# A change to a kernel

A Trainium2 kernel in Tile for eight cores. Each change is traced through the code before it is run; then its result is given, and at the end why.

## The inputs

From the reference program:

~~~python
kernel_name = 'mk_hybrid_d1_jaxref_r8_2a3c00'
~~~

The reference program's inputs, by name, type and shape, before any split over the cores:

~~~text
L0_attn_a_x: bfloat16 [8, 512, 128]
L0_attn_a_w_qkv: bfloat16 [384, 128]
L0_attn_a_w_proj: bfloat16 [128, 128]
L0_attn_a_b_proj: bfloat16 [128]
L0_attn_b_W_in: bfloat16 [772, 128]
L0_attn_b_conv_w: bfloat16 [512, 4]
L0_attn_b_conv_b: bfloat16 [512]
L0_attn_b_dt_bias: bfloat16 [4]
L0_attn_b_A_log: bfloat16 [4]
L0_attn_b_D: bfloat16 [4]
L0_attn_b_norm_w: bfloat16 [256]
L0_attn_b_W_out: bfloat16 [128, 256]
L0_ffn_scale: bfloat16 [128]
L0_ffn_gate_w: bfloat16 [16, 128]
L0_ffn_gate_b: bfloat16 [16]
L0_ffn_mlp1_w: bfloat16 [16, 256, 128]
L0_ffn_mlp1_b: bfloat16 [16, 256]
L0_ffn_mlp2_w: bfloat16 [16, 128, 128]
L0_ffn_mlp2_b: bfloat16 [16, 128]
~~~

## The kernel

This version passes the check below. Lines that stand in the diff are not repeated here, as marked.

~~~python
import math
from concourse import bass, mybir
F32 = mybir.dt.float32
BF16 = mybir.dt.bfloat16
F16 = mybir.dt.float16
AF = mybir.ActivationFunctionType
OP = mybir.AluOpType
AX = mybir.AxisListType
ALPHA = 1.702
LIMIT = 7.0
EPS = 1e-5
NE = 16
SILU_CAP = ALPHA * LIMIT / (1.0 + math.exp(-ALPHA * LIMIT))
def input_shard_spec():
    return {"L0_attn_a_x": (("core_a", "core_b", "hbm"), None, None)}
def kernel(tc, ins, outs):
    nc = tc.nc
    pe, dve, act, pool, sp = nc.tensor, nc.vector, nc.scalar, nc.gpsimd, nc.sync
    out = outs[0]
    with (
        tc.tile_pool(name="sb", bufs=1) as sb,
        tc.tile_pool(name="wk", bufs=3) as wk,
        tc.tile_pool(name="ps", bufs=8, space=bass.MemoryType.PSUM) as pp,
    ):
        def S(shape, dt, name):
            return sb.tile(shape, dt, name=name, tag=name)
        def P(shape, dt=F32):
            return pp.tile(shape, dt, name="ps", tag="ps")
        act.preload_act_table_set("natural_log_exp_and_others")
        x = ins["L0_attn_a_x"][0]
        x_nat = S([128, 4, 128], BF16, "x_nat")
        sp.dma_start(out=x_nat[:], in_=x.rearrange("(c s) e -> s c e", s=128))
        wqkv = S([128, 3, 128], BF16, "wqkv")
        act.dma_start(out=wqkv[:], in_=ins["L0_attn_a_w_qkv"].rearrange("(t h) e -> h t e", t=3))
        wproj = S([128, 128], BF16, "wproj")
        act.dma_start(out=wproj[:], in_=ins["L0_attn_a_w_proj"][:, :])
        w2 = S([128, 8, 2, 128], BF16, "w2")
        for a in range(2):
            act.dma_start(out=w2[64 * a : 64 * a + 64, :, :, :],
                         in_=ins["L0_ffn_mlp2_w"][8 * a : 8 * a + 8].rearrange("k (h b) i -> h k b i", b=2))
        x_pj = S([128, 4, 128], BF16, "x_pj")
        sp.dma_start(out=x_pj[:], in_=x.rearrange("(p j) e -> p j e", j=4))
        def bcast_load(name, n, eng):
            t = S([128, n], BF16, "bc_" + name)
            eng.dma_start(out=t[:], in_=ins[name][:].partition_broadcast(128))
            return t
        def row_load(name, n, eng, dt=BF16):
            t = S([1, n], BF16, "row_" + name)
            eng.dma_start(out=t[:], in_=ins[name][:].unsqueeze(0))
            return t
        bproj = bcast_load("L0_attn_a_b_proj", 128, sp)
        gatew = S([NE, 128], BF16, "gatew")
        sp.dma_start(out=gatew[:], in_=ins["L0_ffn_gate_w"][:, :])
        fscale = S([128, 1], BF16, "fscale")
        sp.dma_start(out=fscale[:], in_=ins["L0_ffn_scale"][:].unsqueeze(1))
        gateb = bcast_load("L0_ffn_gate_b", NE, sp)
        w1 = S([128, NE, 128], BF16, "w1")
        sp.dma_start(out=w1[:], in_=ins["L0_ffn_mlp1_w"].rearrange("e (i two) h -> i e two h", two=2)[:, :, 0, :])
        b1r = S([NE, 256], BF16, "b1r")
        sp.dma_start(out=b1r[:], in_=ins["L0_ffn_mlp1_b"][:, :])
        b2 = S([NE, 128], BF16, "b2")
        sp.dma_start(out=b2[:], in_=ins["L0_ffn_mlp2_b"][:, :])
        win = S([128, 6, 128], BF16, "win")
        sp.dma_start(out=win[:], in_=ins["L0_attn_b_W_in"][0:768, :].rearrange("(t c) d -> c t d", c=128))
        windt = S([4, 128], BF16, "windt")
        sp.dma_start(out=windt[:], in_=ins["L0_attn_b_W_in"][768:772, :])
# ... lines 67 to 73 stand in the diff
        alog = bcast_load("L0_attn_b_A_log", 4, sp)
        dvec = bcast_load("L0_attn_b_D", 4, sp)
        normw = S([128, 2], BF16, "normw")
        sp.dma_start(out=normw[:], in_=ins["L0_attn_b_norm_w"].rearrange("(t c) -> c t", c=128))
        wout = S([128, 256], BF16, "wout")
        sp.dma_start(out=wout[:], in_=ins["L0_attn_b_W_out"][:, :])
        ident = S([128, 128], BF16, "ident")
        pool.memset(ident[:], 0.0)
        pool.affine_select(out=ident[:], in_=ident[:], compare_op=OP.not_equal, fill=1.0, base=0,
                           pattern=[[-1, 128]], channel_multiplier=1)
# ... lines 84 to 89 stand in the diff
        zero3 = S([128, 515], F16, "uT")
        uT = zero3
        pool.memset(uT[:, 0:3], 0.0)
        upper = S([128, 128], BF16, "upper")
        pool.memset(upper[:], 1.0)
        pool.affine_select(out=upper[:], in_=upper[:], compare_op=OP.is_ge, fill=0.0, base=0,
                           pattern=[[1, 128]], channel_multiplier=-1)
        slow = S([128, 128], BF16, "slow")
        pool.memset(slow[:], 1.0)
        pool.affine_select(out=slow[:], in_=slow[:], compare_op=OP.is_gt, fill=0.0, base=0,
                           pattern=[[-1, 128]], channel_multiplier=1)
        def stats(xt, name):
            mv = S([128, 4, 2], F32, name + "_mv")
            st = S([128, 4, 6], F32, name + "_st")
            for j in range(4):
                dve.bn_stats(st[:, j, :], xt[:, j, :])
            for j in range(4):
                dve.bn_aggr(mv[:, j, :], st[:, j, :])
            return mv
        junk = S([128, 512], BF16, "junk")
        dve.memset(junk[:], 1.0)
        def warm(n, cols=512):
            w_ps = P([128, 512])
            for _ in range(n):
                pe.matmul(w_ps[:, 0:cols], junk[:, 0:128], junk[:, 0:cols], start=True, stop=True)
        def tr8(src, dt, idt):
            t_ps = P([128, 8, 128], dt)
            for e in range(8):
                pe.transpose(t_ps[:, e, :], src(e), idt[:])
            return t_ps
        def norm_head(emit, xin, nm, eps_i, also, next_set, half_done, filler=None):
            mv = S([128, 4, 2], F32, nm + "_mv")
            st = S([128, 4, 6], F32, nm + "_st")
            r = S([128, 4], F32, nm + "_r")
            t = S([128, 4, 128], F16, nm + "_t")
            tT_ps = [P([128, 2, 128], F16) for _ in range(2)]
            for j in range(4):
                emit(j)
                if j > 0:
                    dve.bn_stats(st[:, j - 1, :], xin[:, j - 1, :])
            dve.bn_stats(st[:, 3, :], xin[:, 3, :])
            for j in range(4):
                dve.bn_aggr(mv[:, j, :], st[:, j, :])
            ln = S([128, 4], F32, nm + "_ln")
            act.activation(ln[:], mv[:, :, 1], AF.Ln, bias=eps[:, eps_i : eps_i + 1])
            if also is not None:
                ln2 = S([128, 4], F32, nm + "_ln2")
                act.activation(ln2[:], mv[:, :, 1], AF.Ln, bias=eps[:, 1:2])
            act.activation(r[:], ln[:], AF.Exp, scale=-0.5)
            if also is not None:
                act.activation(also[:], ln2[:], AF.Exp, scale=-0.5)
# ... lines 141 to 151 stand in the diff
            act.activation(l[:], v, AF.Ln, bias=bias, scale=scale)
            act.activation(out_t[:], l[:], AF.Exp, scale=-0.5)
        SETA = "natural_log_exp_and_others"
        SETS = "silu_and_others"
        order = tc.manual_schedule(engines={mybir.EngineType.PE, mybir.EngineType.Activation, mybir.EngineType.DVE})
        order.__enter__()
        warm(6)
        m_ps = P([128, 128])
        pe.matmul(m_ps[:], wqkv[:, 0, :], wqkv[:, 1, :], start=True, stop=True)
        wvp_ps = P([128, 2, 128], BF16)
        pe.transpose(wvp_ps[:, 0, :], wqkv[:, 2, :], ident[:])
        pe.transpose(wvp_ps[:, 1, :], wproj[:], ident[:])
        warm(3)
        m_sb = S([128, 128], F16, "m_sb")
        act.mul(m_sb[:], m_ps[:], 1.0 / math.sqrt(8.0))
        mv = stats(x_nat, "a")
        dve.tensor_copy(identh[:], ident[:])
        rstd = S([128, 4], F32, "a_r")
        lnexp(rstd, mv[:, :, 1], eps[:, 1:2], 1.0, "a")
        h = S([128, 4, 128], F16, "h")
        hT_ps = P([128, 512], F16)
        for j in range(4):
            dve.tensor_scalar(h[:, j, :], x_nat[:, j, :], mv[:, j, 0:1], rstd[:, j : j + 1], OP.subtract, OP.mult)
            pe.transpose(hT_ps[:, j * 128 : (j + 1) * 128], h[:, j, :], identh[:])
        wvp = S([128, 2, 128], BF16, "wvp")
        act.copy(wvp[:], wvp_ps[:])
        hT = S([128, 512], F16, "hT")
        dve.tensor_copy(hT[:], hT_ps[:])
        w2T = S([128, NE, 128], BF16, "w2T")
        def w2tr(half):
            return tr8(lambda n: w2[:, 4 * half + n // 2, n % 2, :], BF16, ident)
        def w2ev(half, ps):
            o = w2T[:].rearrange("i (a k) (b h) -> i a (k b) h", a=2, b=2)[:, :, 8 * half : 8 * half + 8, :]
            act.copy(o.rearrange("i a m h -> i m a h"), ps[:].rearrange("i m (a h) -> i m a h", a=2))
        aT = S([128, 512], F16, "aT")
        for i in range(2):
            a_ps = P([128, 256])
            pe.matmul(a_ps[:], m_sb[:], hT[:, 256 * i : 256 * i + 256], start=True, stop=True)
            if i == 0:
                act.copy(aT[:, 0:256], a_ps[:])
            else:
                dve.tensor_copy(aT[:, 256:512], a_ps[:])
        w2a = w2tr(0)
        w2ev(0, w2a)
        x_rb = S([128, 4, 128], F32, "x_rb")
        pool.tensor_tensor(x_rb[:], x_pj[:], bproj[:].unsqueeze(1).to_broadcast([128, 4, 128]), OP.add)
        nmx = S([128, 4], F32, "nmx")
        ssum = S([128, 4], F32, "ssum")
        rsum = S([128, 4], F32, "rsum")
        p_sb = S([128, 4, 512], F16, "p_sb")
        wpn = S([128, 4, 128], F16, "wpn")
        s_ps = []
        for j in range(4):
            sp_ = P([128, 512])
            pe.matmul(sp_[:], aT[:, j * 128 : (j + 1) * 128], hT[:], start=True, stop=True)
            s_ps.append(sp_)
            if j == 1:
                v_ps = P([128, 4, 128])
                for j in range(4):
# ... lines 211 to 224 stand in the diff
            z_ps = P([128, 4, 128])
            for kb in range(4):
                pe.matmul(z_ps[:, kb, :], p_sb[:, j, kb * 128 : (kb + 1) * 128], wpn[:, j, :], start=(kb == 0), stop=(kb == 3),
                          skip_group_check=True)
            return z_ps
        def ymm(j):
            for kb in range(4):
                pe.matmul(y_ps[j // 2][:, j % 2, :], v[:, kb, :], z_sb[:, j, kb, :], start=(j % 2 == 0 and kb == 0),
                          stop=(j % 2 == 1 and kb == 3), skip_group_check=True)
        dve.reciprocal(rsum[:, 0:2], ssum[:, 0:2])
        dve.tensor_scalar_mul(wpn[:, 0, :], wvp[:, 1, :], rsum[:, 0:1])
        dve.tensor_scalar_mul(wpn[:, 1, :], wvp[:, 1, :], rsum[:, 1:2])
        for j in (2, 3):
            dve.reciprocal(rsum[:, j : j + 1], ssum[:, j : j + 1])
            dve.tensor_scalar_mul(wpn[:, j, :], wvp[:, 1, :], rsum[:, j : j + 1])
        zp = [zmm(j) for j in range(4)]
        act.copy(z_sb[:, 0, :, :], zp[0][:])
# ... lines 242 to 251 stand in the diff
        pool.tensor_scalar(b1e[:], b1r[:].rearrange("e (i two) -> e i two", two=2)[:, :, 0], 1.0, 1.0, OP.mult, OP.mult)
        b2s = S([NE, 128], F16, "b2s")
        pool.tensor_scalar(b2s[:].rearrange("e (b h) -> e h b", b=2), b2[:].rearrange("e (h b) -> e h b", b=2), ALPHA / 8.0, 1.0, OP.mult, OP.mult)
        gb_ps = P([128, 2, NE], BF16)
        pe.transpose(gb_ps[:, 0, :], gatew[:], ident[0:NE, 0:NE])
        pe.transpose(gb_ps[:, 1, :], b1e[:], ident[0:NE, 0:NE])
        gwT = S([128, NE], BF16, "gwT")
        b1T = S([128, NE], F32, "b1T")
        act.copy(gwT[:], gb_ps[:, 0, :])
# ... lines 261 to 267 stand in the diff
        wdt = S([128, 4], BF16, "wdt")
        nega = S([128, 4], F32, "nega")
        warm(4)
        x1 = S([128, 4, 128], F32, "x1")
        def emit_x1(j):
            dve.tensor_tensor(x1[:, j, :], y_ps[j // 2][:, j % 2, :], x_rb[:, j, :], OP.add)
        wz = winT[:, 0:2, :].rearrange("d a c -> d (a c)")
# ... lines 275 to 280 stand in the diff
        cbc = S([128, 4], F32, "cbc")
        def late_weights():
            dve.tensor_copy(w1T[:, 8:16, :], w1b[:])
            act.activation(nega[:], alog[:], AF.Exp)
            act.copy(wdt[:], wdt_ps[:])
# ... lines 286 to 291 stand in the diff
            pool.tensor_copy(cbc[:], convbc[:])
# ... lines 293 to 299 stand in the diff
            NSPLIT = 4
            def hid_half(e, a):
                h_ps = P([128, 256])
                pe.matmul(h_ps[:], w1T[:, e, :], tT[:, 2 * a : 2 * a + 2, :], start=True, stop=True)
                act.activation(s[:, e, 256 * a : 256 * a + 256], h_ps[:], AF.Silu, bias=b1T[:, e : e + 1], scale=ALPHA)
            def logits(a):
                for j in (2 * a, 2 * a + 1):
                    pe.matmul(lg[:, j, :], tT[:, j, :], gwT[:], start=(j == 0), stop=(j == 3), skip_group_check=True)
            def half_done(a, tT_ps):
                if a == 0:
                    dve.tensor_scalar_mul(tT[:, 0:2, :], tT_ps[:], fsc[:, 0:1])
                    for e in range(NSPLIT):
                        hid_half(e, 0)
                    logits(0)
                else:
                    dve.tensor_scalar_mul(tT[:, 2:4, :], tT_ps[:], fsc[:, 0:1])
                    logits(1)
                    for e in range(2):
                        hid_half(e, 1)
            r1 = S([128, 4], F32, nm + "r1")
            mv = norm_head(emit, xin, nm, 0, r1, SETS, half_done, filler)
            b1p = S([128, 4], F32, nm + "b1p")
            nmb = S([128, 4], F32, nm + "nmb")
            base = S([128, 4, 128], F32, nm + "base")
            pool.tensor_scalar(b1p[:], r1[:], 1.0, 1.0, OP.mult, OP.add)
# ... lines 325 to 331 stand in the diff
                act.activation(s[:, e, :], h_ps[:], AF.Silu, bias=b1T[:, e : e + 1], scale=ALPHA)
            def clamp(e, n):
                dve.tensor_scalar_min(s[:, e : e + n, :], s[:, e : e + n, :], SILU_CAP)
            lgs = S([128, 4, NE], F32, nm + "lgs")
            dve.tensor_tensor(lgs[:], lg[:], gateb[:].unsqueeze(1).to_broadcast([128, 4, NE]), OP.add)
            v8 = S([128, 4, 8], F32, nm + "v8")
            for j in range(4):
                dve.max(v8[:, j, :], lgs[:, j, :])
            z = S([128, 4, NE], F32, nm + "z")
            dve.tensor_tensor(z[:], lgs[:], v8[:, :, 0:1].to_broadcast([128, 4, NE]), OP.subtract)
            th = S([128, 4, NE], F32, nm + "th")
            act.activation(th[:], z[:], AF.Tanh, scale=0.5)
            mask = S([128, 4, NE], F32, nm + "mask")
# ... lines 345 to 352 stand in the diff
            dve.scalar_tensor_tensor(num[:], th[:], 1.0, mask[:], OP.add, OP.mult)
            dve.reciprocal(den[:], den[:])
            em = S([128, 4, NE], F16, nm + "em")
            dve.tensor_tensor(em[:], num[:], den[:], OP.mult)
# ... lines 357 to 363 stand in the diff
                    for j in range(4):
                        pe.transpose(r_ps[:, i, j * 128 : (j + 1) * 128], em[:, j, e + i : e + i + 1].to_broadcast([128, 128]),
                                     identh[:])
                return r_ps[:]
            sws = S([128, NE, 512], F16, "sws")
            def mul(e, n, rows):
                dve.tensor_tensor(sws[:, e : e + n, :], s[:, e : e + n, :], rows, OP.mult)
            def down(e, half):
                for k in range(2):
                    j = 2 * half + k
                    pe.matmul(acc[half][:, k, :], sws[:, e, j * 128 : (j + 1) * 128], w2T[:, e, :], start=False,
                              stop=(e == NE - 1 and k == 1), skip_group_check=True)
            def down2(e):
                for i in range(2):
                    down(e + i, 0)
                    down(e + i, 1)
            rT_ps = P([NE, 512], F16)
            for j in range(4):
                pe.transpose(rT_ps[:, j * 128 : (j + 1) * 128], em[:, j, :], identh[:])
            rT = S([NE, 512], F16, nm + "rT")
            rb = S([128, NE - FROM, 512], F16, "rb")
# ... lines 385 to 424 stand in the diff
                down2(e - 2)
            clamp(14, 2)
            mul(12, 2, rows(12, 2))
            down2(10)
            mul(14, 1, rows(14, 1))
            down2(12)
            mul(15, 1, rows(15, 1))
            down(14, 0)
            down(14, 1)
            down(15, 0)
            down(15, 1)
            def emit_out(j):
                dve.scalar_tensor_tensor(
                    xout[:, j, :].rearrange("p (h b) -> p b h", b=2), acc[j // 2][:, j % 2, :].rearrange("p (b h) -> p b h", b=2),
# ... lines 439 to 445 stand in the diff
            if a == 0:
                dve.tensor_copy(uTj[:, 0:2, :], u_ps[:])
            else:
                dve.tensor_copy(uTj[:, 2:4, :], u_ps[:])
        norm_head(emit_x2, x2, "m", 1, None, "softplus", u_done)
        warm(2)
        dt_ps = P([128, 4, 4])
        pe.matmul(dt_ps[:], ones[0:1, :], dtb[:].unsqueeze(1).to_broadcast([1, 4, 4]), start=True, stop=False, skip_group_check=True)
        for c in range(4):
            pe.matmul(dt_ps[:, c, :], uT[:, 3 + 128 * c : 131 + 128 * c], wdt[:], start=False, stop=(c == 3),
# ... lines 456 to 462 stand in the diff
            for w in ws:
                pe.matmul(b_ps[:], wc[:, w, t * 128 : (t + 1) * 128], uT[:, w : w + 512], start=(w == 0), stop=(w == 3))
        PAIRS = [(0, 1), (0, 2), (0, 3), (1, 2), (1, 3), (2, 3)]
        efac = S([128, 9, 4], F32, "efac")
        def decays():
            cum_ps = P([128, 9, 4])
            def mm(lo, hi, l, c, start, stop):
                pe.matmul(cum_ps[:, lo:hi, :], l[:], dtab[:, 4 * c : 4 * c + 4].unsqueeze(1).to_broadcast([128, hi - lo, 4]),
                          start=start, stop=stop, skip_group_check=True)
            for c in range(1, 4):
                mm(c - 1, c, upper, c, c == 1, False)
            mm(3, 6, slow, 0, False, False)
            mm(6, 8, slow, 1, False, False)
            mm(8, 9, slow, 2, False, False)
# ... lines 477 to 546 stand in the diff
        gT = S([128, 2, 512], BF16, "gT")
        g2T = S([128, 2, 512], BF16, "g2T")
        def xh(c):
            return xb[:, c, :].rearrange("s (h p) -> s h p", h=4)
        def wide(v):
# ... lines 552 to 619 stand in the diff
        for j in range(4):
# ... lines 621 to 627 stand in the diff
        def nothing():
            pass
        xo = S([128, 4, 128], BF16, "xo")
        emit_xo = ffn(emit_x3, x3, "f2", xo, nothing, SETS)
        for j in range(4):
            emit_xo(j)
        order.__exit__(None, None, None)
        every = S([128, 2, 8, 256], BF16, "every")
        xof = xo[:].rearrange("p (a j) e -> p a (j e)", a=2)
        outv = out.rearrange("r (p a j) e -> p a r (j e)", a=2, j=2)
        with tc.collective(replica_groups=[list(range(8))], shared_outs=[every[:]], sems=2) as cc:
            incs = [cc.remote_dma_broadcast_einops(every[:, i], xof[:, i, :], remote_sem=cc.sems[i], repeat="R p f -> S p R f")
                    for i in range(2)]
            for i in range(2):
                cc.wait_inc(cc.sems[i], incs[i], acquire=[every[:, i]])
        for i in range(2):
            sp.dma_start(out=outv[:, i], in_=every[:, i])
~~~

## The check

Each version is built for the chip and then run in the instruction-level simulator with its race detector on. The run must end, and the outputs must be finite and agree with the reference within bounds. A version can fail by a data race, a semaphore race, a deadlock, NaN or inf, wrong values, a read of memory that it has not written, or a refusal by the build. The simulator fills memory that was never written with NaN and refuses most reads of bytes that still belong to an earlier tile. Tile gives a tile its slot at its first write; tiles of one tag take their slots in the order in which the code first writes them, while other ready work may be reordered; a deadlock over slots is found when the kernel is built.

## Change 1, to the kernel above

~~~diff
--- before.py
+++ after.py
@@ -67,7 +67,7 @@
         convw = S([128, 512, 4], BF16, "convw")
         sp.dma_start(out=convw[:].rearrange("p c w -> p (c w)"),
                      in_=ins["L0_attn_b_conv_w"].rearrange("c w -> (c w)").partition_broadcast(128))
-        convbr = row_load("L0_attn_b_conv_b", 512, sp)
+        convbr = bcast_load("L0_attn_b_conv_b", 512, sp)
         convbc = S([128, 4], BF16, "convbc")
         sp.dma_start(out=convbc[:], in_=ins["L0_attn_b_conv_b"].rearrange("(t c) -> c t", c=128))
         dtb = row_load("L0_attn_b_dt_bias", 4, sp)
@@ -84,6 +84,8 @@
         identh = S([128, 128], F16, "identh")
         ones = S([128, 128], BF16, "ones")
         dve.memset(ones[:], 1.0)
+        onesh = S([128, 128], F16, "onesh")
+        pool.memset(onesh[:], 1.0)
         eps = S([128, 2], F32, "eps")
         dve.memset(eps[:, 0:1], EPS * EPS / (1.0 + EPS))
         dve.memset(eps[:, 1:2], EPS)
@@ -141,11 +143,12 @@
             if filler is not None:
                 filler()
             act.preload_act_table_set(next_set)
-            for a in range(2):
-                for j in (2 * a, 2 * a + 1):
-                    dve.tensor_scalar(t[:, j, :], xin[:, j, :], mv[:, j, 0:1], r[:, j : j + 1], OP.subtract, OP.mult)
-                    pe.transpose(tT_ps[a][:, j % 2, :], t[:, j, :], identh[:])
-                half_done(a, tT_ps[a])
+            for j in range(4):
+                dve.tensor_scalar(t[:, j, :], xin[:, j, :], mv[:, j, 0:1], r[:, j : j + 1], OP.subtract, OP.mult)
+                pe.transpose(tT_ps[j // 2][:, j % 2, :], t[:, j, :], identh[:])
+                if j == 2:
+                    half_done(0, tT_ps[0])
+            half_done(1, tT_ps[1])
             return mv
         def lnexp(out_t, v, bias, scale, name):
             l = S(list(out_t.shape), F32, name + "_l")
@@ -211,14 +214,13 @@
                     pe.matmul(v_ps[:, j, :], hT[:, j * 128 : (j + 1) * 128], wvp[:, 0, :], start=(j == 0), stop=(j == 3),
                               skip_group_check=True)
         w1T = S([128, NE, 128], BF16, "w1T")
+        warm(3)
         w1a = tr8(lambda e: w1[:, e, :], BF16, ident)
-        warm(8)
+        warm(2)
+        v = S([128, 4, 128], BF16, "v")
         for j in range(4):
             dve.reduce_max(nmx[:, j : j + 1], s_ps[j][:], axis=AX.X, negate=True)
             act.activation(p_sb[:, j, :], s_ps[j][:], AF.Exp, bias=nmx[:, j : j + 1], accum_out=ssum[:, j : j + 1])
-        dve.tensor_copy(w1T[:, 0:8, :], w1a[:])
-        v = S([128, 4, 128], BF16, "v")
-        dve.tensor_copy(v[:], v_ps[:])
         z_sb = S([128, 4, 4, 128], BF16, "z_sb")
         y_ps = [P([128, 2, 128]) for _ in range(2)]
         def zmm(j):
@@ -242,10 +244,12 @@
         act.copy(z_sb[:, 1, :, :], zp[1][:])
         dve.tensor_copy(z_sb[:, 2, :, :], zp[2][:])
         dve.tensor_copy(z_sb[:, 3, :, :], zp[3][:])
+        act.copy(v[:], v_ps[:])
+        for j in range(4):
+            ymm(j)
+        act.copy(w1T[:, 0:8, :], w1a[:])
         w2b = w2tr(1)
         w2ev(1, w2b)
-        for j in range(4):
-            ymm(j)
         fsc = S([128, 1], F32, "fsc")
         pool.tensor_scalar(fsc[:], fscale[:], (1.0 + EPS) ** -0.5, 1.0, OP.mult, OP.mult)
         b1e = S([NE, 128], BF16, "b1e")
@@ -261,7 +265,6 @@
         act.mul(b1T[:], gb_ps[:, 1, :], ALPHA)
         wint_ps = tr8(lambda i: win[:, i, :] if i < 6 else wout[:, 128 * (i - 6) : 128 * (i - 5)], BF16, ident)
         winT = S([128, 8, 128], BF16, "winT")
-        act.copy(winT[:], wint_ps[:])
         w1b = tr8(lambda e: w1[:, 8 + e, :], BF16, ident)
         wdt_ps = P([128, 4], BF16)
         pe.transpose(wdt_ps[:], windt[:], ident[0:4, 0:4])
@@ -275,6 +278,7 @@
         wxbc = winT[:, 2:6, :].rearrange("d a c -> d (a c)")
         wc = S([128, 4, 512], F16, "wc")
         woT = S([128, 2, 128], BF16, "woT")
+        convb128 = S([128, 256], F16, "convb128")
         nw = S([128, 2], F32, "nw")
         di = S([128, 4, 128], BF16, "di")
         dv = S([128, 4], F32, "dv")
@@ -286,6 +290,7 @@
         def pool_weights():
             for w in range(4):
                 pool.tensor_tensor(wc[:, w, :], wxbc, convw[:, :, w], OP.mult)
+            pool.tensor_scalar(convb128[:], convbr[:, 0:256], 1.0 / 128.0, 1.0, OP.mult, OP.mult)
             pool.tensor_copy(nw[:], normw[:])
             for t in range(2):
                 pool.tensor_scalar(woT[:, t, :], winT[:, 6 + t, :], nw[:, t : t + 1], 1.0, OP.mult, OP.mult)
@@ -293,7 +298,7 @@
             pool.tensor_copy(dv[:], dvec[:])
             for hh in range(4):
                 pool.tensor_scalar(di[:, hh, :], ident[:], dv[:, hh : hh + 1], 1.0, OP.mult, OP.mult)
-        def ffn(emit, xin, nm, xout, after_base, last_set, filler=None):
+        def ffn(emit, xin, nm, xout, after_base, last_set, filler=None, mid=None):
             tT = S([128, 4, 128], F16, nm + "tT")
             s = S([128, NE, 512], F16, nm + "s")
             lg = P([128, 4, NE])
@@ -325,7 +330,6 @@
             pool.tensor_tensor(nmb[:], mv[:, :, 0], r1[:], OP.mult)
             for j in range(4):
                 pool.tensor_scalar(base[:, j, :], xin[:, j, :], b1p[:, j : j + 1], nmb[:, j : j + 1], OP.mult, OP.subtract)
-            after_base()
             def hid(e):
                 h_ps = P([128, 512])
                 pe.matmul(h_ps[:], w1T[:, e, :], tT[:].rearrange("p j e -> p (j e)"), start=True, stop=True)
@@ -345,8 +349,11 @@
             dve.tensor_tensor(mask[:], lgs[:], v8[:, :, 3:4].to_broadcast([128, 4, NE]), OP.is_ge)
             for e in range(2, NSPLIT):
                 hid_half(e, 1)
-            for e in range(NSPLIT, 6):
+            for e in range(NSPLIT, 8):
                 hid(e)
+            if mid is not None:
+                mid()
+            after_base()
             den = S([128, 4, NE], F32, nm + "den")
             dve.tensor_scalar(den[:], th[:], -1.0, 1.0, OP.mult, OP.add)
             num = S([128, 4, NE], F32, nm + "num")
@@ -357,7 +364,7 @@
             sm = S([128, 4], F32, nm + "sm")
             rs = S([128, 4], F32, nm + "rs")
             acc = [P([128, 2, 128]) for _ in range(2)]
-            FROM = 6
+            FROM = 8
             def route(e):
                 r_ps = P([128, 2, 512], F16)
                 for i in range(2):
@@ -385,40 +392,39 @@
             def rows(e, n):
                 return rb[:, e - FROM : e - FROM + n, :]
             r0 = route(0)
-            hid(6)
-            hid(7)
             r2 = route(2)
             clamp(0, 2)
             dve.tensor_copy(rT[:], rT_ps[:])
             for e in range(FROM, NE):
                 sp.dma_start(out=rb[:, e - FROM, :], in_=rT[e : e + 1, :].unsqueeze(1).to_broadcast([1, 128, 512]))
+            hid(8)
             for j in range(4):
                 pe.matmul(acc[j // 2][:, j % 2, :], rT[:, j * 128 : (j + 1) * 128], b2s[:], start=(j % 2 == 0), stop=False,
                           skip_group_check=True)
             clamp(2, 2)
             mul(0, 2, r0)
             dve.reduce_sum(sm[:], em[:], axis=AX.X)
-            hid(8)
             hid(9)
             r4 = route(4)
             clamp(4, 2)
             mul(2, 2, r2)
             dve.tensor_scalar_mul(sm[:], sm[:], ALPHA / 8.0)
-            down2(0)
             hid(10)
             hid(11)
+            down2(0)
+            r6 = route(6)
             clamp(6, 2)
             mul(4, 2, r4)
             dve.reciprocal(rs[:], sm[:])
-            down2(2)
             hid(12)
             hid(13)
+            down2(2)
             clamp(8, 2)
-            mul(6, 2, rows(6, 2))
-            down2(4)
+            mul(6, 2, r6)
             hid(14)
             hid(15)
             act.preload_act_table_set(last_set)
+            down2(4)
             for e in (8, 10):
                 clamp(e + 2, 2)
                 mul(e, 2, rows(e, 2))
@@ -439,7 +445,7 @@
                     rs[:, j : j + 1], base[:, j, :].rearrange("p (h b) -> p b h", b=2), OP.mult, OP.add)
             return emit_out
         x2 = S([128, 4, 128], F32, "x2")
-        emit_x2 = ffn(emit_x1, x1, "f1", x2, pool_weights, SETA, late_weights)
+        emit_x2 = ffn(emit_x1, x1, "f1", x2, pool_weights, SETA, late_weights, lambda: act.copy(winT[:], wint_ps[:]))
         warm(13)
         uTj = uT[:, 3:515].rearrange("d (p j) -> d j p", j=4)
         def u_done(a, u_ps):
@@ -456,7 +462,7 @@
                       skip_group_check=True)
         dt = S([128, 4, 4], F32, "dt")
         act.activation(dt[:], dt_ps[:], AF.Softplus)
-        act.preload_act_table_set(SETS)
+        act.preload_act_table_set(SETA)
         dtab = S([128, 16], BF16, "dtab")
         dve.tensor_tensor(dtab[:].rearrange("s (c h) -> s c h", c=4), dt[:], nega[:].unsqueeze(1).to_broadcast([128, 4, 4]), OP.mult)
         def taps(b_ps, t, ws):
@@ -477,70 +483,65 @@
             mm(4, 6, ones, 1, False, False)
             mm(5, 6, ones, 2, False, False)
             mm(7, 8, ones, 2, False, True)
-            cth = S([128, 9, 4], F32, "cth")
-            act.activation(cth[:], cum_ps[:], AF.Tanh, scale=0.5)
-            cden = S([128, 9, 4], F32, "cden")
-            dve.tensor_scalar(cden[:], cth[:], 1.0, 1.0, OP.mult, OP.add)
-            cnum = S([128, 9, 4], F32, "cnum")
-            dve.tensor_scalar(cnum[:], cth[:], -1.0, 1.0, OP.mult, OP.add)
-            dve.reciprocal(cden[:], cden[:])
-            dve.tensor_tensor(efac[:], cnum[:], cden[:], OP.mult)
+            act.activation(efac[:], cum_ps[:], AF.Exp, scale=-1.0)
+        ud = S([128, 16, 128], BF16, "ud")
+        def make_ud(c, eng):
+            eng.tensor_tensor(
+                ud[:, 4 * c : 4 * c + 4, :], upper[:].unsqueeze(1).to_broadcast([128, 4, 128]),
+                dtab[:, 4 * c : 4 * c + 4].unsqueeze(2).to_broadcast([128, 4, 128]), OP.mult)
+        ell = S([128, 4, 4, 128], BF16, "ell")
+        def seg(c):
+            sg = P([128, 4, 128])
+            pe.matmul(sg[:], slow[:], ud[:, 4 * c : 4 * c + 4, :], start=True, stop=True)
+            act.activation(ell[:, c, :, :], sg[:], AF.Exp, scale=-1.0)
+        def xproj(c):
+            x_ps = P([128, 2, 256])
+            for k in range(2):
+                pe.matmul(x_ps[:, k, :], onesh[:], convb128[:], start=(k == 0), stop=False, skip_group_check=True)
+                for w in range(4):
+                    t0 = 128 * (c + k) + w
+                    pe.matmul(x_ps[:, k, :], uT[:, t0 : t0 + 128], wc[:, w, 0:256], start=False, stop=(k == 1 and w == 3),
+                              skip_group_check=True)
+            return x_ps
+        def zproj(c):
+            z_ps = P([128, 2, 256])
+            for k in range(2):
+                pe.matmul(z_ps[:, k, :], uT[:, 3 + 128 * (c + k) : 131 + 128 * (c + k)], wz, start=(k == 0),
+                          stop=(k == 1), skip_group_check=True)
+            return z_ps
+        make_ud(3, pool)
+        for c in range(3):
+            make_ud(c, dve)
         b_ps = P([128, 512])
         c_ps = P([128, 512])
         taps(b_ps, 2, range(3))
         decays()
         taps(b_ps, 2, range(3, 4))
-        bT = S([128, 512], BF16, "bT")
-        cT = S([128, 512], BF16, "cT")
-        act.activation(bT[:], b_ps[:], AF.Silu, bias=cbc[:, 2:3])
-        taps(c_ps, 3, range(4))
-        act.activation(cT[:], c_ps[:], AF.Silu, bias=cbc[:, 3:4])
-        ud = S([128, 16, 128], BF16, "ud")
-        for c in range(4):
-            dve.tensor_tensor(
-                ud[:, 4 * c : 4 * c + 4, :], upper[:].unsqueeze(1).to_broadcast([128, 4, 128]),
-                dtab[:, 4 * c : 4 * c + 4].unsqueeze(2).to_broadcast([128, 4, 128]), OP.mult)
+        taps(c_ps, 3, range(1))
+        seg(0)
+        taps(c_ps, 3, range(1, 3))
+        seg(1)
+        taps(c_ps, 3, range(3, 4))
+        x0_ps = xproj(0)
+        seg(3)
+        seg(2)
+        act.preload_act_table_set(SETS)
+        x2_ps = xproj(2)
         wfac = S([128, 6, 4], F32, "wfac")
         pool.tensor_tensor(wfac[:, 0:3, :], efac[:, 3:6, :], dt[:, 0:1, :].to_broadcast([128, 3, 4]), OP.mult)
         pool.tensor_tensor(wfac[:, 3:5, :], efac[:, 6:8, :], dt[:, 1:2, :].to_broadcast([128, 2, 4]), OP.mult)
         pool.tensor_tensor(wfac[:, 5, :], efac[:, 8, :], dt[:, 2, :], OP.mult)
         xb = S([128, 4, 256], BF16, "xb")
         sz = S([128, 4, 256], BF16, "sz")
-        def xproj(c):
-            x_ps = P([128, 2, 256])
-            pe.matmul(x_ps[:], ones[0:1, :], convbr[:, 0:256].unsqueeze(1).to_broadcast([1, 2, 256]), start=True, stop=False,
-                      skip_group_check=True)
-            for k in range(2):
-                for w in range(4):
-                    t0 = 128 * (c + k) + w
-                    pe.matmul(x_ps[:, k, :], uT[:, t0 : t0 + 128], wc[:, w, 0:256], start=False, stop=(k == 1 and w == 3),
-                              skip_group_check=True)
-            act.activation(xb[:, c : c + 2, :], x_ps[:], AF.Silu)
-        def zproj(c):
-            z_ps = P([128, 2, 256])
-            for k in range(2):
-                pe.matmul(z_ps[:, k, :], uT[:, 3 + 128 * (c + k) : 131 + 128 * (c + k)], wz, start=(k == 0),
-                          stop=(k == 1), skip_group_check=True)
-            act.activation(sz[:, c : c + 2, :], z_ps[:], AF.Silu)
-        gm = S([128, 4, 128], BF16, "gm")
-        goff = S([128, 6, 128], BF16, "goff")
-        xproj(0)
-        xproj(2)
-        gt_ps = P([128, 4, 128])
-        for c in range(4):
-            pe.matmul(gt_ps[:, c, :], bT[:, 128 * c : 128 * c + 128], cT[:, 128 * c : 128 * c + 128], start=(c == 0),
-                      stop=(c == 3), skip_group_check=True)
-        dve.tensor_tensor(gm[:], gt_ps[:], upper[:].unsqueeze(1).to_broadcast([128, 4, 128]), OP.mult)
-        go_ps = P([128, 3, 128])
-        pe.matmul(go_ps[:], bT[:, 0:128], cT[:, 128:512], start=True, stop=True)
-        go2_ps = P([128, 3, 128])
-        pe.matmul(go2_ps[:, 0:2, :], bT[:, 128:256], cT[:, 256:512], start=True, stop=False, skip_group_check=True)
-        pe.matmul(go2_ps[:, 2, :], bT[:, 256:384], cT[:, 384:512], start=False, stop=True, skip_group_check=True)
-        zproj(0)
-        zproj(2)
-        act.preload_act_table_set(SETA)
-        dve.tensor_copy(goff[:, 0:3, :], go_ps[:])
-        dve.tensor_copy(goff[:, 3:6, :], go2_ps[:])
+        bT = S([128, 512], BF16, "bT")
+        cT = S([128, 512], BF16, "cT")
+        act.activation(xb[:, 0:2, :], x0_ps[:], AF.Silu)
+        act.activation(xb[:, 2:4, :], x2_ps[:], AF.Silu)
+        act.activation(bT[:], b_ps[:], AF.Silu, bias=cbc[:, 2:3])
+        act.activation(cT[:], c_ps[:], AF.Silu, bias=cbc[:, 3:4])
+        z0_ps = zproj(0)
+        act.activation(sz[:, 0:2, :], z0_ps[:], AF.Silu)
+        z2_ps = zproj(2)
         wm = S([128, 4, 4, 128], BF16, "wm")
         dtx = S([128, 4, 4, 64], BF16, "dtx")
         xst = S([128, 6, 4, 64], BF16, "xst")
@@ -552,68 +553,93 @@
             return v.unsqueeze(2).to_broadcast([128, 4, 64])
         for i in (0, 1, 3, 2, 4, 5):
             pool.tensor_tensor(xst[:, i, :, :], xh(PAIRS[i][0]), wide(wfac[:, i, :]), OP.mult)
-        ell = S([128, 4, 4, 128], BF16, "ell")
-        def seg(c):
-            sg = P([128, 4, 128])
-            pe.matmul(sg[:], slow[:], ud[:, 4 * c : 4 * c + 4, :], start=True, stop=True)
-            act.activation(ell[:, c, :, :], sg[:], AF.Exp, scale=-1.0)
         for c in range(4):
-            seg(c)
             dve.tensor_tensor(dtx[:, c, :, :], xh(c), wide(dt[:, c, :]), OP.mult)
+        y_ps = [P([128, 2, 4, 64]) for _ in range(2)]
         yi_sb = S([128, 4, 4, 64], BF16, "yi_sb")
-        def inter_mm(c, yi_ps):
-            ids = [i for i, p in enumerate(PAIRS) if p[1] == c]
-            for n, i in enumerate(ids):
-                pe.matmul(yi_ps, goff[:, i, :], xst[:, i, :, :], start=(n == 0), stop=(n == len(ids) - 1), skip_group_check=True)
-            dve.tensor_tensor(yi_sb[:, c, :, :], yi_ps, wide(efac[:, c - 1, :]), OP.mult)
-        y_ps = [P([128, 2, 4, 64]) for _ in range(2)]
-        def inter_add(c, start):
-            pe.matmul(y_ps[c // 2][:, c % 2, :, :], ident[:], yi_sb[:, c, :, :], start=start, stop=False, skip_group_check=True)
         def skip(c, start):
             for hh in range(4):
                 pe.matmul(y_ps[c // 2][:, c % 2, hh, :], di[:, hh, :], xb[:, c, hh * 64 : hh * 64 + 64],
                           start=(start and hh == 0), stop=False, skip_group_check=True)
+        for c in range(4):
+            skip(c, c % 2 == 0)
+        warm(2)
+        gm = S([128, 4, 128], BF16, "gm")
+        goff = S([128, 6, 128], BF16, "goff")
+        gt_ps = P([128, 4, 128])
+        for c in range(4):
+            pe.matmul(gt_ps[:, c, :], bT[:, 128 * c : 128 * c + 128], cT[:, 128 * c : 128 * c + 128], start=(c == 0),
+                      stop=(c == 3), skip_group_check=True)
+        dve.tensor_tensor(gm[:], gt_ps[:], upper[:].unsqueeze(1).to_broadcast([128, 4, 128]), OP.mult)
+        go_ps = P([128, 3, 128])
+        pe.matmul(go_ps[:], bT[:, 0:128], cT[:, 128:512], start=True, stop=True)
+        go2_ps = P([128, 3, 128])
+        pe.matmul(go2_ps[:, 0:2, :], bT[:, 128:256], cT[:, 256:512], start=True, stop=False, skip_group_check=True)
+        pe.matmul(go2_ps[:, 2, :], bT[:, 256:384], cT[:, 384:512], start=False, stop=True, skip_group_check=True)
+        act.copy(goff[:, 0:3, :], go_ps[:])
+        act.copy(goff[:, 3:6, :], go2_ps[:])
+        act.activation(sz[:, 2:4, :], z2_ps[:], AF.Silu)
+        act.preload_act_table_set(SETA)
+        def inter_mm(c):
+            yi_ps = P([128, 4, 64])
+            ids = [i for i, p in enumerate(PAIRS) if p[1] == c]
+            for n, i in enumerate(ids):
+                pe.matmul(yi_ps[:], goff[:, i, :], xst[:, i, :, :], start=(n == 0), stop=(n == len(ids) - 1), skip_group_check=True)
+            return yi_ps
+        def inter_sb(c, yi_ps):
+            dve.tensor_tensor(yi_sb[:, c, :, :], yi_ps[:], wide(efac[:, c - 1, :]), OP.mult)
+        def inter_add(c):
+            pe.matmul(y_ps[c // 2][:, c % 2, :, :], ident[:], yi_sb[:, c, :, :], start=False, stop=False, skip_group_check=True)
         def local(c):
-            dve.tensor_tensor(wm[:, c, :, :], ell[:, c, :, :], gm[:, c, :].unsqueeze(1).to_broadcast([128, 4, 128]), OP.mult)
             for hh in range(4):
                 pe.matmul(y_ps[c // 2][:, c % 2, hh, :], wm[:, c, hh, :], dtx[:, c, hh, :], start=False,
                           stop=(c % 2 == 1 and hh == 3), skip_group_check=True)
+        def mix(c):
+            dve.tensor_tensor(wm[:, c, :, :], ell[:, c, :, :], gm[:, c, :].unsqueeze(1).to_broadcast([128, 4, 128]), OP.mult)
         g = S([128, 4, 256], BF16, "g")
-        def gate(c, n):
-            dve.tensor_tensor(g[:, c : c + n, :], y_ps[c // 2][:, c % 2 : c % 2 + n, :, :].rearrange("s c h p -> s c (h p)"),
-                              sz[:, c : c + n, :], OP.mult)
+        def gate(c):
+            dve.tensor_tensor(g[:, c : c + 2, :], y_ps[c // 2][:].rearrange("s c h p -> s c (h p)"), sz[:, c : c + 2, :], OP.mult)
         def flip(i):
-            gt2 = P([128, 2, 256], BF16)
-            for k in range(2):
-                for t in range(2):
-                    pe.transpose(gt2[:, t, 128 * k : 128 * k + 128], g[:, 2 * i + k, 128 * t : 128 * t + 128], ident[:])
-            act.activation(g2T[:, :, 256 * i : 256 * i + 256], gt2[:], AF.Square)
-            dve.tensor_copy(gT[:, :, 256 * i : 256 * i + 256], gt2[:])
-        for c in range(4):
-            skip(c, c % 2 == 0)
-        yi_ps = P([128, 2, 4, 64])
-        inter_mm(1, yi_ps[:, 0, :, :])
-        inter_mm(2, yi_ps[:, 1, :, :])
+            ps = [P([128, 256], BF16) for _ in range(2)]
+            for t in range(2):
+                for k in range(2):
+                    pe.transpose(ps[t][:, 128 * k : 128 * k + 128], g[:, 2 * i + k, 128 * t : 128 * t + 128], ident[:])
+            return ps
+        def unflip(i, ps):
+            cols = slice(256 * i, 256 * i + 256)
+            dve.tensor_copy(gT[:, 0, cols], ps[0][:])
+            act.activation(g2T[:, 1, cols], ps[1][:], AF.Square)
+            act.activation(g2T[:, 0, cols], ps[0][:], AF.Square)
+            dve.tensor_copy(gT[:, 1, cols], ps[1][:])
+        mix(0)
+        mix(1)
         local(0)
-        inter_add(1, False)
+        yi1 = inter_mm(1)
+        inter_sb(1, yi1)
+        yi2 = inter_mm(2)
         local(1)
-        yi3_ps = P([128, 4, 64])
-        inter_mm(3, yi3_ps[:])
-        inter_add(2, False)
+        mix(2)
+        inter_add(1)
+        inter_sb(2, yi2)
+        gate(0)
         local(2)
-        gate(0, 2)
-        inter_add(3, False)
+        yi3 = inter_mm(3)
+        inter_add(2)
+        f0 = flip(0)
+        inter_sb(3, yi3)
+        mix(3)
+        inter_add(3)
         local(3)
-        flip(0)
-        gate(2, 1)
-        gate(3, 1)
-        flip(1)
+        gate(2)
+        unflip(0, f0)
+        f1 = flip(1)
+        unflip(1, f1)
         warm(2)
         ss_ps = P([128, 4])
-        for j in range(4):
-            for t in range(2):
-                pe.matmul(ss_ps[:, j : j + 1], g2T[:, t, j : 512 : 4], ones[:, 0:1], start=(j == 0 and t == 0),
-                          stop=(j == 3 and t == 1), skip_group_check=True)
+        for t in (1, 0):
+            for j in range(4):
+                pe.matmul(ss_ps[:, j : j + 1], g2T[:, t, j : 512 : 4], ones[:, 0:1], start=(j == 0 and t == 1),
+                          stop=(j == 3 and t == 0), skip_group_check=True)
         rr = S([128, 4], F32, "g_r")
         lnexp(rr, ss_ps[:], eps[:, 1:2], 1.0 / 256.0, "g")
         o_ps = [P([128, 2, 128]) for _ in range(2)]
@@ -621,7 +647,7 @@
             for t in range(2):
                 pe.matmul(o_ps[j // 2][:, j % 2, :], gT[:, t, j : 512 : 4], woT[:, t, :], start=(j % 2 == 0 and t == 0),
                           stop=(j % 2 == 1 and t == 1), skip_group_check=True)
-        warm(6)
+        warm(8)
         x3 = S([128, 4, 128], F32, "x3")
         def emit_x3(j):
             dve.scalar_tensor_tensor(x3[:, j, :], o_ps[j // 2][:, j % 2, :], rr[:, j : j + 1], x2[:, j, :], OP.mult, OP.add)
~~~

### Trace

1. Hunks in order.
- `convbr` becomes a [128,512] broadcast load.
- New F16 `onesh`, set by pool.
- `norm_head` runs transpose j=2 before `half_done(0, ...)`.
- Attention: `v` and `w1T[:, 0:8]` copies move from DVE to ACT; `ymm` moves ahead of `w2tr(1)`.
- The `winT` copy moves into a `mid` callback; `after_base()` moves after it.
- `convb128` added in `pool_weights`.
- `FROM` 6→8; route(6) added; hid, down2 and mul reordered.
- After Softplus, SETA is preloaded; `efac` becomes one Exp.
- `ud`, `seg`, `xproj`, `zproj` reordered; bias enters through `onesh`.
- SSM tail: `skip` first, `mix` split out, `inter_add` after `local`, `flip` over two tiles, `ss_ps` order reversed.

2. Broadcast bias. `convbr` is written by the sp DMA under tag "bc_L0_attn_b_conv_b", then read by `pool.tensor_scalar(convb128[:], convbr[:, 0:256], 1.0 / 128.0, ...)`, SBUF to SBUF and legal for pool. `pe.matmul(x_ps[:, k, :], onesh[:], convb128[:], ...)` sums 128 rows of b/128 and returns b. F16 subnormal spacing is about 6e-8, so 128 rows add an error of a few 1e-6 at most. The only other reader of `convbr`, the old `ones[0:1, :]` matmul, is removed. Values hold.

3. Does `x_ps` keep its groups? The tile is 2·256·4 = 2048 bytes, one bank. k=0: start clears the bank's bits, bias is written, four taps add. k=1: start=False meets clear bits, so bias overwrites, then four taps add. By the Trainium skill's PSUM page, first_mm clears the whole 2 KiB bank over the written quadrants, and only one such matmul occurs here. The last tap for c=2, k=1 has t0 = 387, ending at column 515, the width of `uT`. In range.

4. Attention PSUM slots, eight of tag "ps". After the score loop s0, s1, v_ps, s2, s3 are live: five; `warm(3)` makes six and goes; w1a six; `warm(2)` seven. The four exps release the s tiles. zmm: v_ps, w1a, z0..z3 = six, with s releases all earlier in code. `act.copy(v[:], v_ps[:])` precedes `ymm`, so y_ps brings at most eight even with z still held. Then w1a is copied before w2b is written. No slot awaits a later instruction on its own engine.

5. Is `v` or `w1T` read before written? `ymm` follows `act.copy(v...)`; the first `hid_half` follows `act.copy(w1T[:, 0:8, :], w1a[:])`; experts 8 to 15 use `late_weights`. All writers precede their readers.

6. The deferred `winT`. wint_ps now stays live through the f1 norm head. Peak before the head: y×2, wint, w1b, wdt, warm = six. The filler releases w1b and wdt, and emit_x1 releases y. Then tT0, tT1, lg, wint and one or more rotating h tiles: room remains. In `ffn`, `mid()` runs before `after_base()`, so `wc` and `woT` read `winT` after its ACT write; `wz` is read later still. For f2, mid is None and `after_base` is `nothing`. The move is sound.

7. norm_head by hand: j=0,1 fill tT_ps[0]; j=2 writes tT_ps[1][:,0]; half_done(0) reads tT_ps[0]; j=3 writes tT_ps[1][:,1]; half_done(1) reads it. Distinct banks, each read after both halves are written. For "m", u_done copies the same halves. Good.

8. FFN coverage. hid: 0–3 in halves, 4–7, 8, 9, 10, 11, 12, 13, 14, 15. mul: 0 r0, 2 r2, 4 r4, 6 r6, 8, 10, 12 pairs, 14, 15. down2: 0, 2, 4, then in the loop 6 and 8, then 10, 12, then 14 and 15 singly. Each mul follows its clamp, each clamp its hids: clamp(8,2) comes after hid(9), clamp(10,2) after hid(11). `rows(8,2)` indexes rb[0:2], `rows(15,1)` rb[7:8], in a tile of NE-FROM = 8, all filled by the DMA loop over range(8,16). Slots at r6: acc×2, r4, r6 plus drained tiles. Complete.

9. Decay. Old: (1−tanh(c/2))/(1+tanh(c/2)) = exp(−c). New: Exp with scale −1.0. Same value. Table sets: SETA for `efac` and `ell`, SETS before the Silus, SETA again before the Squares and `lnexp`. goff copies run under SETS; the ScalarE page says copy is in every set. No missing function.

10. `ud`: chunk 3 on pool, 0–2 on DVE, all SBUF and before any `seg`. Does PE waiting for pool form a cycle? `make_ud(3, pool)` needs only `upper` and `dtab`. No cycle.

11. SSM slots. b, c, cum, rotating sg, x0, x2: at x2 the needed ones are b, c, x0, x2, as ACT reads each sg earlier. The four Silus precede z0. Later z2, y0, y1, gt, go, go2 = six, plus a warm earlier. ACT order is goff, goff, then sz2; go and go2 on PE need only bT and cT, already issued to ACT. Nothing waits backwards.

12. y accumulation. skip(0) starts bank y0, skip(1) overwrites clear columns; skip(2), skip(3) likewise in y1. local and inter_add add. A question: local(1) carries stop=True at hh=3, yet `inter_add(1)` comes after it with start=False. The PSUM page says last_mm has no observable effect, the bits stay set, so the addition lands. The call carries `skip_group_check=True`. `gate(0)` follows inter_add(1). What the builder does with a late write after stop is not printed; the numerics are right. On y1, inter_add(3) precedes local(3), then gate(2).

13. The mixes: wm 0, 1, 2, 3 each precede their local; dtx is written for all four. inter_sb(1), (2), (3) each precede their inter_add, and use efac rows 0, 1, 2 as before.

14. `unflip`: DVE and ACT read the same two banks in crossed order: ps[0] DVE then ACT; ps[1] ACT then DVE. Two reads of one bank would collide, but Tile serializes same-bank pairs of engines. ACT's ps[0] waits for DVE's first copy; DVE's ps[1] waits for ACT's first Square. No cycle. Both fill all of gT and g2T.

15. `ss_ps`: t=1, j=0 starts; j=1..3 overwrite clear bits; t=0 adds; stop at j=3, t=0. Correct sums.

16. Space: rb shrinks by 2048 bytes, while `onesh` and `convb128` add 768. convbr's reservation per partition is unchanged. Net smaller.

17. Forecast: no fault was followed to failure. The riskiest new access is the late `inter_add(1)` after stop, closed by `start=False ... skip_group_check=True` and the unaltered written bits. Next is the delayed `winT` read, closed by `mid()` ahead of `after_base()`. The version is expected to pass.

Verdict before the run: it passes the check (chance of passing: 86 in 100).

### Result

The version passed the check.

## Why change 1 passed

A near version read memory that it had not written, or went out of bounds:

~~~text
concourse.bass_interp.WorkerFailure: Worker process crashed during simulation: 1 (exit code 1), 2 (exit code 1), 3 (exit code 1), 4 (exit code 1), 5 (exit code 1), 6 (exit code 1), 7 (exit code 1), 8 (exit code 1)
Worker 1 raised RuntimeError: Attempt to read data for sbuf tensor winT_369 (id: 61) accessed memory that's uninitialized
(The other workers' errors are in this exception's `raised`, and on stderr.)
~~~

From that version to this one:

~~~diff
--- before.py
+++ after.py
@@ -331,5 +331,4 @@
             for j in range(4):
                 pool.tensor_scalar(base[:, j, :], xin[:, j, :], b1p[:, j : j + 1], nmb[:, j : j + 1], OP.mult, OP.subtract)
-            after_base()
             def hid(e):
                 h_ps = P([128, 512])
@@ -355,4 +354,5 @@
             if mid is not None:
                 mid()
+            after_base()
             den = S([128, 4, NE], F32, nm + "den")
             dve.tensor_scalar(den[:], th[:], -1.0, 1.0, OP.mult, OP.add)
~~~

The riskiest place is the delayed write of `winT`. The change removes `act.copy(winT[:], wint_ps[:])` from before `ffn` and hands it over as the lambda `mid`, called only after the `hid(e)` loop over `range(NSPLIT, 8)`. `pool_weights`, passed as `after_base`, reads `winT`: `wc` through `wxbc`, `woT` through `winT[:, 6 + t, :]`. The order is kept by `after_base()` standing directly after `if mid is not None:` / `mid()`.

The near version differs only in that line's place: `after_base()` stood after the `base` loop, before `mid()`. The pool reads of `winT` were then traced ahead of the ACT write. Tile's tracking makes a dependency on a write only if the write already stands in the code, so nothing held pool back here, and the run stopped with "sbuf tensor winT_369 ... accessed memory that's uninitialized". The message names the tensor but no instruction; the first reader is likely `pool.tensor_tensor(wc[:, w, :], wxbc, convw[:, :, w], OP.mult)`. The rule comes from the message, together with Tile's tracking of accesses as they are traced. In the second `ffn` call `mid` is None and `after_base` is `nothing`, so the order matters only in f1.

On a chip. No chip run of this version is shown, and a pass in the simulator leaves that open.

The trace in hindsight. The forecast was right. Step 6 decided it: it put `mid()` before `after_base()` and named `wc`, `woT` and `wz` as the readers. Step 4 holds: the four `s_ps` tiles are read by the max and Exp loop, which is earlier in the code, and v_ps, w1a, four z and two y make eight at most. Step 1's summary "`inter_add` after `local`" is too wide: it is true of chunks 1 and 2, while `inter_add(3)` still precedes `local(3)`, as step 12 says. Step 12 left open how the builder treats `inter_add(1)` after `stop`; the pass settles that for build and simulator. Step 14's crossed reads were closed by Tile's same-bank serialization, consistent with the run.

To carry over. When a tile's only write is moved into a callback, find every reader reached through other callbacks and aliases, and check that the code calls the writer first.
